# A change to a kernel

A Trainium2 kernel in Tile for eight cores. Each change is traced through the code before it is run; then its result is given, and at the end why.

## The reference

~~~python
import numpy as np
import jax
import jax.numpy as jnp
def _softmax(x, axis=-1):
    return jax.nn.softmax(x, axis=axis)
def _gelu(x):
    return jax.nn.gelu(x, approximate=True)
def _silu(x):
    return jax.nn.silu(x)
def _sigmoid(x):
    return jax.nn.sigmoid(x)
def _layernorm(x, axis=-1, eps=1e-5):
    m = jnp.mean(x, axis=axis, keepdims=True)
    v = jnp.var(x, axis=axis, keepdims=True)
    return (x - m) / jnp.sqrt(v + eps)
def _scatter_add(tgt, idx, src, axis=0):
    return tgt.at[idx].add(src)
def _segment_sum(src, seg, n):
    return jax.ops.segment_sum(src, seg, n)
kernel_name = 'mk_rec_standalone_d1_rec_c7bc2d'
def setup_float32(seed: int = 0):
    np.random.seed(seed)
    _w = jnp.asarray
    def _rec_inputs():
        import jax
        import jax.numpy as jnp
        _rk = jax.random.key(0)
        r_xi = -0.00246261 + 1.0015 * jax.random.normal(jax.random.fold_in(_rk, 1), (1024, 39, 16), jnp.float32)
        r_xj = -0.00224831 + 0.998178 * jax.random.normal(jax.random.fold_in(_rk, 2), (1024, 39, 16), jnp.float32)
        return r_xi, r_xj
    r_xi, r_xj = _rec_inputs()
    def _L0_rec_setup():
        import jax, jax.numpy as jnp
        import numpy as np
        B, F0, F1, E, C = (256, 39, 39, 16, 1)
        _ROWS, _COLS = np.tril_indices(F1, k=-1)
        I = _ROWS.shape[0]
        BN_EPS = 1e-05
        key = jax.random.key(0)
        k1, k2, k3 = jax.random.split(key, 3)
        xi = jax.random.normal(k1, (B, F0, E), dtype=jnp.float32)
        xj = jax.random.normal(k2, (B, F1, E), dtype=jnp.float32)
        bound = float(np.sqrt(6.0 / (E + E)))
        W = jax.random.uniform(k3, (C, E, E), dtype=jnp.float32, minval=-bound, maxval=bound)
        gamma = jnp.ones((I,), dtype=jnp.float32)
        beta = jnp.zeros((I,), dtype=jnp.float32)
        return {'xi': xi, 'xj': xj, 'W': W, 'gamma': gamma, 'beta': beta}
    _L0_rec_all = _L0_rec_setup()
    _L0_rec_in = {k: v for k, v in _L0_rec_all.items() if k in ('W', 'gamma', 'beta', )}
    del _L0_rec_all
    return {
        "r_xi": r_xi,
        "r_xj": r_xj,
        "L0_rec_W": _L0_rec_in["W"],
        "L0_rec_gamma": _L0_rec_in["gamma"],
        "L0_rec_beta": _L0_rec_in["beta"],
    }
def reference_float32(r_xi, r_xj, L0_rec_W, L0_rec_gamma, L0_rec_beta):
    import jax
    import jax.numpy as jnp
    def _L0_rec_ref(xi, xj, W, gamma, beta):
        import jax, jax.numpy as jnp
        import numpy as np
        B, F0, F1, E, C = (256, 39, 39, 16, 1)
        _ROWS, _COLS = np.tril_indices(F1, k=-1)
        I = _ROWS.shape[0]
        BN_EPS = 1e-05
        rows = jnp.asarray(_ROWS)
        cols = jnp.asarray(_COLS)
        cross = xj[:, rows, :, None] * xi[:, cols, None, :]
        mean = jnp.mean(cross, axis=(0, 2, 3), keepdims=True)
        var = jnp.mean(jnp.square(cross - mean), axis=(0, 2, 3), keepdims=True)
        normed = (cross - mean) * jax.lax.rsqrt(var + BN_EPS)
        normed = normed * gamma[None, :, None, None] + beta[None, :, None, None]
        out = normed[:, :, None, :, :] * W[None, None, :, :, :]
        return jnp.transpose(out, (0, 2, 1, 3, 4))
    y = _L0_rec_ref(r_xi, r_xj, L0_rec_W, L0_rec_gamma, L0_rec_beta)
    return y
def setup_inputs():
    return {k: jnp.asarray(v).astype(jnp.bfloat16) for k, v in setup_float32(0).items()}
def reference(**inputs):
    out = reference_float32(**{k: v.astype(jnp.float32) for k, v in inputs.items()})
    return jax.tree.map(lambda v: v.astype(jnp.bfloat16), out)
~~~

## The kernel

This version passes the check below.

~~~python
from concourse import bass, mybir
from concourse.libnrt import get_dma_mask_from_physical, logical_to_physical_core_id
from concourse.replica_groups import PhysicalAddress
FP = mybir.dt.float32
BF = mybir.dt.bfloat16
ACTF = mybir.ActivationFunctionType
OP = mybir.AluOpType
AX = mybir.AxisListType
F, E = 39, 16
NP = F * (F - 1) // 2
EE = E * E
NB = 1024
GROUPS = [list(range(8))]
CH = 12
NORM = ("vvv", "vvaa", "vvaaa", "vavava")
R1 = F - 1
ARMS = 128
EPS = 1e-5
EARLY = 4
ARRIVAL = ((1,), (2, 4), (3, 5), (6, 7))
def sem_of(n):
    return ((0, 1, 2, 2), False) if n == 0 else ((0, 0, 1, 1), True) if n == 1 else ((0, 1, 2, 2), True)
def input_shard_spec():
    b = (("core_a", "core_b", "hbm"), None, None)
    return {"r_xi": b, "r_xj": b}
def tri(r):
    return r * (r - 1) // 2
def segments(i0, i1):
    out = []
    for r in range(F - 1, 0, -1):
        a, b = max(i0, tri(r)), min(i1, tri(r + 1))
        if a < b:
            out.append((r, a - tri(r), b - tri(r), a))
    return out
def steps():
    sizes, left = [], NP
    for n in (3, 4, 5, 6, 7, 8, 9, 10, 11):
        sizes.append(n)
        left -= n
    while left:
        sizes.append(min(CH, left))
        left -= sizes[-1]
    out, top = [], NP
    for n in sizes:
        out.append((top - n, top))
        top -= n
    return out
def popcount(m):
    return bin(m).count("1")
def kernel(tc, ins, outs):
    nc = tc.nc
    xi, xj, w = ins["r_xi"], ins["r_xj"], ins["L0_rec_W"]
    gamma, beta = ins["L0_rec_gamma"], ins["L0_rec_beta"]
    out = outs[0]
    o = out[:, 0].rearrange("b i d e -> b (i d e)")
    with (
        tc.sbuf_pool(name="const", bufs=1) as cp,
        tc.sbuf_pool(name="work", bufs=2) as wp,
        tc.sbuf_pool(name="recv", bufs=3) as rp,
        tc.psum_pool(name="ps", bufs=2) as pp,
    ):
        plan = steps()
        e0 = plan[EARLY - 1][0] - tri(R1)
        ne = R1 - e0
        xi_t = cp.tile([128, R1, E], BF, name="xi_t")
        xj_t = cp.tile([128, F, E], BF, name="xj_t")
        w_t = cp.tile([128, E, E], BF, name="w_t")
        g_t = cp.tile([128, NP], BF, name="g_t")
        b_t = cp.tile([128, NP], BF, name="b_t")
        gb_c = cp.tile([ne, 2], BF, name="gb_c")
        nc.sync.dma_start(out=xi_t[:, e0:R1], in_=xi[:, e0:R1])
        nc.scalar.dma_start(out=xj_t[:, R1:F], in_=xj[:, R1:F])
        nc.sync.dma_start(out=xi_t[:, 0:e0], in_=xi[:, 0:e0])
        nc.gpsimd.dma_start(out=gb_c[:, 0:1], in_=gamma[NP - ne : NP].unsqueeze(1))
        nc.gpsimd.dma_start(out=gb_c[:, 1:2], in_=beta[NP - ne : NP].unsqueeze(1))
        nc.sync.dma_start(out=xj_t[:, 0:R1], in_=xj[:, 0:R1])
        nc.sync.dma_start(out=w_t[:], in_=w[0].partition_broadcast(128))
        pid = nc.sync.partition_id()
        is0 = pid == 0
        def behind(inst, first):
            tc.add_manual_dep(
                inst.ins, first.ins.name,
                mybir.DependencyInfo(mybir.DependencyClass.NoSync, mybir.DependencyReason.DATA),
                reason="order of the first steps",
            )
            return inst
        last = {}
        def next_on(eng, inst):
            if eng in last:
                behind(inst, last[eng])
            last[eng] = inst
            return inst
        ident = cp.tile([F, F], FP, name="ident")
        nc.gpsimd.memset(ident[:], 0.0)
        nc.gpsimd.affine_select(
            out=ident[:], in_=ident[:], pattern=[[-1, F]], base=0,
            channel_multiplier=1, compare_op=OP.not_equal, fill=1.0,
        )
        warm = cp.tile([128, 1], FP, name="warm")
        nc.vector.memset(warm[:], 1.0)
        next_on("a", nc.scalar.activation(warm[:], warm[:], ACTF.Sqrt))
        eps = cp.tile([128, 1], FP, name="eps")
        nc.vector.memset(eps[:], EPS)
        ones = cp.tile([ne, 1], FP, name="ones")
        nc.vector.memset(ones[:], 1.0)
        dg = cp.tile([ne, 2, ne], FP, name="dg")
        db = cp.tile([ne, 2, ne], FP, name="db")
        nc.vector.memset(db[:, 0], 0.0)
        share = 1.0 / (NB * EE)
        xjes = {}
        def expand(r):
            x = wp.tile([128, E, E], BF, name="xje", bufs=3)
            inst = nc.scalar.activation(x[:], xj_t[:, r].unsqueeze(2).broadcast_to([128, E, E]), ACTF.Copy)
            xjes[r] = x
            return next_on("a", inst) if r == R1 else behind(inst, last["a"])
        half = ne // 2
        sq1 = cp.tile([128, ne + 1, E], FP, name="sq1")
        q1 = cp.tile([128, ne + 1], FP, name="q1")
        part1 = cp.tile([ne, 2], FP, name="part1")
        every1 = cp.tile([ne, 8, 2], FP, name="every1")
        late = xi_t[:, e0 + half : R1]
        next_on("v", nc.vector.tensor_tensor(sq1[:, half:ne], late, late, OP.mult))
        next_on("a", nc.scalar.activation(sq1[:, 0:half], xi_t[:, e0 : e0 + half], ACTF.Square))
        next_on("v", nc.vector.tensor_reduce(q1[:, half:ne], sq1[:, half:ne], axis=AX.X, op=OP.add))
        next_on("a", nc.scalar.activation(sq1[:, ne], xj_t[:, R1], ACTF.Square, accum_out=q1[:, ne:]))
        next_on("v", nc.vector.tensor_reduce(q1[:, 0:half], sq1[:, 0:half], axis=AX.X, op=OP.add))
        gram = pp.tile([ne, E], FP, name="gram", bufs=1)
        for e in range(E):
            next_on("p", nc.tensor.matmul(
                gram[:], lhsT=xi_t[:, e0:R1, e], rhs=xj_t[:, R1], start=e == 0, stop=e == E - 1
            ))
        expand(R1)
        gram_sum = cp.tile([ne, E], FP, name="gram_sum")
        next_on("a", nc.scalar.activation(gram_sum[:], gram[:], ACTF.Copy, scale=share, accum_out=part1[:, 0:1]))
        q_ps = pp.tile([ne, 1], FP, name="q_ps", bufs=1)
        next_on("p", nc.tensor.matmul(q_ps[:], lhsT=q1[:, 0:ne], rhs=q1[:, ne:], start=True, stop=True))
        next_on("v", nc.vector.tensor_scalar(part1[:, 1:2], q_ps[:], -share, None, OP.mult))
        part = cp.tile([R1, 2, F], FP, name="part")
        every = cp.tile([R1, 8, 2, F], FP, name="every")
        with tc.collective(replica_groups=GROUPS, shared_outs=[every1[:]], sems=1) as means:
            inc = means.remote_dma_broadcast_einops(
                every1[:], part1[:], remote_sem=means.sems[0], repeat="R p a -> S p R a"
            )
            means.wait_inc(means.sems[0], inc, acquire=[every1[:]])
        raws, done = {}, {}
        def raw(n):
            i0, i1 = plan[n]
            p = wp.tile([128, CH, E, E], BF, name="raw", bufs=3)
            for r, c0, c1, i in segments(i0, i1):
                if r not in xjes:
                    expand(r)
                a, m = i - i0, c1 - c0
                inst = nc.vector.tensor_tensor(
                    p[:, a : a + m],
                    xjes[r][:].unsqueeze(1).broadcast_to([128, m, E, E]),
                    xi_t[:, c0:c1].unsqueeze(2).broadcast_to([128, m, E, E]), OP.mult,
                )
                if n < EARLY:
                    next_on("v", inst)
                else:
                    behind(inst, done[n - 1])
            raws[n] = p
        sq = cp.tile([128, 2, F, E], FP, name="sq")
        sum_xi = cp.tile([128, R1], FP, name="sum_xi")
        m_ps = [pp.tile([R1, F], FP, name=f"m_ps{k}", bufs=1) for k in range(2)]
        def fold(name, x):
            h8 = cp.tile([128, F, 8], FP, name=f"{name}8")
            h4 = cp.tile([128, F, 4], FP, name=f"{name}4")
            n = x.shape[1]
            next_on("g", nc.gpsimd.tensor_tensor(h8[:, 0:n], x[:, :, 0:8], x[:, :, 8:16], OP.add))
            next_on("g", nc.gpsimd.tensor_tensor(h4[:, 0:n], h8[:, 0:n, 0:4], h8[:, 0:n, 4:8], OP.add))
            return [h4[:, 0:n, d] for d in range(4)]
        def mean_matmul(k, left, right):
            pairs = [(x, y) for x in left for y in right]
            for n, (x, y) in enumerate(pairs):
                next_on("p", nc.tensor.matmul(
                    m_ps[k][:], lhsT=x, rhs=y, start=n == 0, stop=n == len(pairs) - 1
                ))
        def put_part(k):
            next_on("v", nc.vector.tensor_scalar(part[:, k], m_ps[k][:], share, None, OP.mult))
        next_on("a", nc.scalar.activation(sq[:, 1], xj_t[:], ACTF.Square))
        mid = R1 // 2
        next_on("a", nc.scalar.activation(sq[:, 0, 0:mid], xi_t[:, 0:mid], ACTF.Square))
        xj_parts = fold("xj", xj_t[:])
        qj_parts = fold("qj", sq[:, 1])
        raw(0)
        for k, d in enumerate((dg[:, 0], db[:, 1])):
            next_on("v", nc.vector.tensor_tensor(
                d, ident[0:ne, 0:ne], gb_c[:, k : k + 1].broadcast_to([ne, ne]), OP.mult
            ))
        st_ps = [pp.tile([128, 2, ne], FP, name=f"st_ps{k}", bufs=1) for k in range(2)]
        for st in st_ps:
            next_on("p", nc.tensor.matmul(
                st[:], lhsT=ones[:].broadcast_to([ne, 128]), rhs=db[:], start=True, stop=False
            ))
        col = cp.tile([ne, 3], FP, name="col")
        next_on("v", nc.vector.tensor_reduce(
            col[:, 0:2], every1[:].rearrange("p r a -> p a r"), axis=AX.X, op=OP.add
        ))
        mean, neg_ex2, rstd = (col[:, k : k + 1] for k in range(3))
        next_on("a", nc.scalar.activation(rstd, mean, ACTF.Abs, scale=mean, bias=neg_ex2))
        next_on("a", nc.scalar.activation(rstd, rstd, ACTF.Sqrt, bias=eps[0:ne]))
        next_on("a", nc.scalar.dma_start(out=g_t[:], in_=gamma[:].partition_broadcast(128)))
        next_on("a", nc.scalar.dma_start(out=b_t[:], in_=beta[:].partition_broadcast(128)))
        next_on("a", nc.scalar.activation(sq[:, 0, mid:R1], xi_t[:, mid:], ACTF.Square))
        next_on("v", nc.vector.tensor_scalar(dg[:, 1], dg[:, 0], mean, -1.0, OP.mult, OP.mult))
        raw(1)
        next_on("v", nc.vector.reciprocal(rstd, rstd))
        for st in st_ps:
            next_on("p", nc.tensor.matmul(
                st[:], lhsT=rstd.broadcast_to([ne, 128]), rhs=dg[:], start=False, stop=True
            ))
        raw(2)
        st1 = cp.tile([128, 2, ne], FP, name="st1")
        next_on("a", nc.scalar.activation(st1[:], st_ps[1][:], ACTF.Copy))
        scales, exchanged = {}, []
        tot = cp.tile([R1, 2, F], FP, name="tot")
        def all_rows():
            nc.vector.tensor_reduce(
                tot[:], every[:].rearrange("p r a f -> p a f r"), axis=AX.X, op=OP.add
            )
            v = cp.tile([R1, F], FP, name="v")
            nc.vector.tensor_tensor(v[:], tot[:, 0], tot[:, 0], OP.mult)
            nc.vector.tensor_tensor(v[:], tot[:, 1], v[:], OP.subtract)
            nc.vector.tensor_scalar(v[:], v[:], 0.0, EPS, OP.max, OP.add)
            nc.scalar.activation(v[:], v[:], ACTF.Sqrt)
            nc.vector.reciprocal(tot[:, 1], v[:])
        def prepare(r):
            if r in scales:
                return
            i = tri(r)
            bc = pp.tile([128, 2, F], FP, name="bc")
            for k in range(2):
                nc.tensor.matmul(
                    bc[:, k], lhsT=tot[:, k, r : r + 1].broadcast_to([R1, 128]), rhs=ident[0:R1], start=True, stop=True
                )
            s = wp.tile([128, F], FP, name="s", bufs=3)
            t = wp.tile([128, F], FP, name="t", bufs=3)
            nc.vector.tensor_tensor(s[:, 0:r], bc[:, 1, 0:r], g_t[:, i : i + r], OP.mult)
            nc.vector.tensor_tensor(t[:, 0:r], bc[:, 0, 0:r], s[:, 0:r], OP.mult)
            nc.vector.tensor_tensor(t[:, 0:r], b_t[:, i : i + r], t[:, 0:r], OP.subtract)
            scales[r] = s, t
        def compute(n):
            i0, i1 = plan[n]
            c = i1 - i0
            if n not in raws:
                raw(n)
            p = raws.pop(n)
            ch = wp.tile([128, CH, E, E], BF, name="ch", bufs=3)
            for r, c0, c1, i in segments(i0, i1):
                if n < EARLY:
                    s, t, first = st1[:, 0], st1[:, 1], e0
                else:
                    prepare(r)
                    (s, t), first = scales[r], 0
                for q in range(c1 - c0):
                    x = p[:, i - i0 + q]
                    k = c0 + q - first
                    sc, bi = s[:, k : k + 1], t[:, k : k + 1]
                    if n < len(NORM) and NORM[n][i - i0 + q] == "v":
                        if n == 0:
                            sc, bi = st_ps[0][:, 0, k : k + 1], st_ps[0][:, 1, k : k + 1]
                        inst = nc.vector.tensor_scalar(x, x, sc, bi, OP.mult, OP.add)
                        if n < EARLY:
                            next_on("v", inst)
                    else:
                        inst = nc.scalar.activation(x, x, ACTF.Identity, scale=sc, bias=bi)
                        if n < EARLY:
                            next_on("a", inst)
            for a, m in ((0, 2), (2, 1)) if n == 0 else ((0, c),):
                done[n] = nc.vector.tensor_tensor(
                    ch[:, a : a + m], p[:, a : a + m], w_t[:].unsqueeze(1).broadcast_to([128, m, E, E]), OP.mult
                )
                if n < EARLY:
                    next_on("v", done[n])
            chunks[n] = ch[:, 0:c].rearrange("p i d e -> p (i d e)")
        def store_own(n):
            i0, i1 = plan[n]
            nc.sync.dma_start(out=o[0:128, i0 * EE : i1 * EE], in_=chunks[n], cond=is0)
        def store(n, groups=range(len(ARRIVAL))):
            i0, i1 = plan[n]
            rows = o[:, i0 * EE : i1 * EE].rearrange("(k p) f -> p k f", p=128)
            for k in groups:
                g = ARRIVAL[k]
                step = g[1] - g[0] if len(g) > 1 else 1
                nc.sync.dma_start(out=rows[:, g[0] : g[-1] + 1 : step], in_=received[n][k], cond=is0)
        def send(n):
            i0, i1 = plan[n]
            fs = (i1 - i0) * EE
            rcs = [
                rp.tile([128, len(g), CH * EE], BF, name=f"rc{k}")[:, :, 0:fs] for k, g in enumerate(ARRIVAL)
            ]
            sem, local = sem_of(n)
            arrivals = max(sem) + 1
            with tc.collective(
                replica_groups=GROUPS, shared_outs=rcs, sems=arrivals + local,
                alternate_barrier_sems=True, stream=f"s{n % 2}",
            ) as cc:
                cc.wait_entry_barrier(synchronizes=rcs)
                for arm in tc.SwitchCoreId([mybir.EngineType.Pool], n=ARMS):
                    node = arm.node_id_4
                    me = arm.logical % 8
                    cores = [logical_to_physical_core_id(arm.logical - me + k, node) for k in range(8)]
                    if me:
                        pa = PhysicalAddress.from_phys(cores[0], node_id=node)
                        for k, g in enumerate(ARRIVAL):
                            if me in g:
                                mask = get_dma_mask_from_physical(arm.pa.phys, cores[0])
                                far = local and popcount(mask) == 8
                                sent = cc.remote_dma(
                                    rcs[k][:, g.index(me)], chunks[n], remote_sem=cc.sems[sem[k]],
                                    local_sem=cc.sems[arrivals] if far else None,
                                    pid=pa.pnc, routing_id=pa.rid,
                                    dma_engine_mask=mask,
                                )
                                if n == 2:
                                    behind(sent, exchanged[0])
                                if far:
                                    cc.wait_inc(
                                        cc.sems[arrivals], 8, acquire_for_writing=[chunks[n]],
                                        block_collective=n >= len(plan) - 2,
                                    )
                    else:
                        for m in range(arrivals):
                            mine = [k for k in range(len(ARRIVAL)) if sem[k] == m]
                            inc = sum(
                                popcount(get_dma_mask_from_physical(cores[j], arm.pa.phys))
                                for k in mine for j in ARRIVAL[k]
                            )
                            cc.wait_inc(cc.sems[m], inc, acquire=[rcs[k] for k in mine])
            received[n] = rcs
        chunks, received = {}, {}
        compute(0)
        store_own(0)
        send(0)
        qi_parts = fold("qi", sq[:, 0, 0:R1])
        mean_matmul(1, qi_parts, qj_parts)
        store(0, (0,))
        with tc.collective(replica_groups=GROUPS, shared_outs=[every[:]], sems=1, stream="all") as all_means:
            all_means.wait_entry_barrier(synchronizes=[every[:]])
        compute(1)
        store_own(1)
        store(0, (1,))
        send(1)
        next_on("v", nc.vector.tensor_reduce(sum_xi[:], xi_t[:], axis=AX.X, op=OP.add))
        mean_matmul(0, [sum_xi[:]], xj_parts)
        compute(2)
        put_part(0)
        put_part(1)
        store_own(2)
        inc = all_means.remote_dma_broadcast_einops(
            every[:], part[:], remote_sem=all_means.sems[0], repeat="R p a f -> S p R a f"
        )
        all_means.wait_inc(all_means.sems[0], inc, acquire=[every[:]])
        exchanged.append(all_means.last_trigger)
        store(0, (2, 3))
        send(2)
        compute(3)
        store(1, (0, 1))
        store_own(3)
        store(1, (2, 3))
        send(3)
        all_rows()
        for n in range(EARLY, len(plan)):
            compute(n)
            store(n - 2, (0, 1, 2, 3) if n == EARLY else (0, 1))
            store_own(n)
            if n > EARLY:
                store(n - 2, (2, 3))
            send(n)
        store(len(plan) - 2)
        store(len(plan) - 1)
~~~

## The check

Each version is built for the chip and then run in the instruction-level simulator with its race detector on. The run must end, and the outputs must be finite and agree with the reference within bounds. A version can fail by a data race, a semaphore race, a deadlock, NaN or inf, wrong values, a read of memory that it has not written, or a refusal by the build. The simulator fills memory that was never written with NaN and refuses most reads of bytes that still belong to an earlier tile. Tile gives a tile its slot at its first write; tiles of one tag take their slots in the order in which the code first writes them, while other ready work may be reordered; a deadlock over slots is found when the kernel is built.

## Change 1, to the kernel above

~~~diff
--- before.py
+++ after.py
@@ -99,8 +99,6 @@
         warm = cp.tile([128, 1], FP, name="warm")
         nc.vector.memset(warm[:], 1.0)
         next_on("a", nc.scalar.activation(warm[:], warm[:], ACTF.Sqrt))
-        eps = cp.tile([128, 1], FP, name="eps")
-        nc.vector.memset(eps[:], EPS)
         ones = cp.tile([ne, 1], FP, name="ones")
         nc.vector.memset(ones[:], 1.0)
         dg = cp.tile([ne, 2, ne], FP, name="dg")
@@ -134,7 +132,7 @@
         next_on("a", nc.scalar.activation(gram_sum[:], gram[:], ACTF.Copy, scale=share, accum_out=part1[:, 0:1]))
         q_ps = pp.tile([ne, 1], FP, name="q_ps", bufs=1)
         next_on("p", nc.tensor.matmul(q_ps[:], lhsT=q1[:, 0:ne], rhs=q1[:, ne:], start=True, stop=True))
-        next_on("v", nc.vector.tensor_scalar(part1[:, 1:2], q_ps[:], -share, None, OP.mult))
+        next_on("v", nc.vector.tensor_scalar(part1[:, 1:2], q_ps[:], -share, -EPS / 8, OP.mult, OP.add))
         part = cp.tile([R1, 2, F], FP, name="part")
         every = cp.tile([R1, 8, 2, F], FP, name="every")
         with tc.collective(replica_groups=GROUPS, shared_outs=[every1[:]], sems=1) as means:
@@ -182,7 +180,6 @@
         mid = R1 // 2
         next_on("a", nc.scalar.activation(sq[:, 0, 0:mid], xi_t[:, 0:mid], ACTF.Square))
         xj_parts = fold("xj", xj_t[:])
-        qj_parts = fold("qj", sq[:, 1])
         raw(0)
         for k, d in enumerate((dg[:, 0], db[:, 1])):
             next_on("v", nc.vector.tensor_tensor(
@@ -198,14 +195,14 @@
             col[:, 0:2], every1[:].rearrange("p r a -> p a r"), axis=AX.X, op=OP.add
         ))
         mean, neg_ex2, rstd = (col[:, k : k + 1] for k in range(3))
-        next_on("a", nc.scalar.activation(rstd, mean, ACTF.Abs, scale=mean, bias=neg_ex2))
-        next_on("a", nc.scalar.activation(rstd, rstd, ACTF.Sqrt, bias=eps[0:ne]))
+        next_on("v", nc.vector.tensor_scalar(rstd, mean, mean, neg_ex2, OP.mult, OP.add))
+        next_on("g", nc.gpsimd.tensor_scalar(rstd, rstd, EPS, -0.5, OP.abs_max, OP.pow))
+        qj_parts = fold("qj", sq[:, 1])
         next_on("a", nc.scalar.dma_start(out=g_t[:], in_=gamma[:].partition_broadcast(128)))
         next_on("a", nc.scalar.dma_start(out=b_t[:], in_=beta[:].partition_broadcast(128)))
         next_on("a", nc.scalar.activation(sq[:, 0, mid:R1], xi_t[:, mid:], ACTF.Square))
         next_on("v", nc.vector.tensor_scalar(dg[:, 1], dg[:, 0], mean, -1.0, OP.mult, OP.mult))
         raw(1)
-        next_on("v", nc.vector.reciprocal(rstd, rstd))
         for st in st_ps:
             next_on("p", nc.tensor.matmul(
                 st[:], lhsT=rstd.broadcast_to([ne, 128]), rhs=dg[:], start=False, stop=True
~~~

### Trace

1. The diff, hunk by hunk.
 - Hunk 1 removes the const tile `eps`, [128, 1] fp32, and its memset.
 - Hunk 2 gives the write of `part1[:, 1:2]` a second immediate: `-share, -EPS / 8, OP.mult, OP.add`.
 - Hunk 3 removes `fold("qj", sq[:, 1])` from before `raw(0)`.
 - Hunk 4 replaces the two ScalarE activations on `rstd` (Abs, then Sqrt) by a VectorE `tensor_scalar` and a GpSimd `tensor_scalar` with `abs_max` and `pow`, and puts the fold after them.
 - Hunk 4 also drops `nc.vector.reciprocal(rstd, rstd)`. No PSUM bank, semaphore or pool tag is added.

2. Does anything still name `eps`? Its one reader was the Sqrt with `bias=eps[0:ne]`, which is removed. `all_rows` uses the Python constant `EPS` as an immediate, and its Sqrt has no bias tile. No name dangles.

3. Arithmetic of the early statistics. The plan starts 3, 4, 5, 6, so `EARLY` steps cover 18 pairs, with `ne` = 18 and `e0` = 20. Each core sends -share·q - EPS/8. `every1` is [18, 8, 2], and the reduce over r sums eight copies, so `neg_ex2` = -E[x²] - EPS. The constant is counted exactly 8 times, matching the eight-core group.

4. The new VectorE line computes `mean * mean + neg_ex2` = mean² - E[x²] - EPS = -(var + EPS). Both pointer scalars are fp32 columns of `col` on partitions 0 to 17, and the input is in the same quadrant. The Trainium skill's VectorE scalar operand rule asks only that two pointer scalars share a dtype, which holds.

5. The GpSimd line: does `pow` see a negative base? `abs_max` with EPS gives max(|-(var + EPS)|, EPS) = var + EPS, and never less than EPS. Raising that to -0.5 gives 1/sqrt(var + EPS), which is what Abs, Sqrt with bias and reciprocal produced. Had `abs_max` meant the absolute value of a plain maximum, the result would be a constant; the name reads as a maximum of magnitudes, and the Trainium skill does not define it. The base stays positive, so no NaN follows.

6. Operand legality on GpSimd. `rstd` is `col[:, 2:3]`, in SBUF, input and output alike, fp32, with immediate scalars. The PSUM prohibition for GpSimd is not touched. The changed `part1` line reads `q_ps` from PSUM, but on VectorE with one tensor input.

7. Is `rstd` written before it is read? VectorE writes `col[:, 2:3]`, GpSimd rewrites it in place, and then the TensorE matmuls read `lhsT=rstd.broadcast_to([ne, 128])`. All three touch one tile, so Tile derives the cross-engine semaphores. The removed reciprocal leaves no reader expecting sqrt: `rstd` appears next only in the two `st` matmuls.

8. Can the Pool queue jam? The chain "g" is now xj fold (two adds), rstd, qj fold (two adds), qi fold (two adds). The rstd waits on VectorE, which waits on `every1` from `means`. The send and `wait_inc` of `means` stand earlier in the code and depend on `part1`, not on either fold. `part1` needs `gram`, `q_ps` and `q1`, from TensorE, ScalarE and VectorE; none reads a GpSimd fold. So no core withholds its send behind the rstd, and the cycle does not form.

9. Does the late fold starve another reader? `qj_parts` is first used in `mean_matmul(1, qi_parts, qj_parts)`, after `send(0)`. The new definition precedes it, and `fold("qi", ...)` still follows it on "g". Its input `sq[:, 1]` is written by a ScalarE Square issued before. In chain "p" the `st` matmuls precede these products and need `rstd`, which precedes the qj fold: a consistent order.

10. ScalarE loses two links, so `next_on` now ties the gamma load behind the half Square of `xi_t`. Neither load needs `rstd`. `expand` still finds `last["a"]`. On VectorE the order is reduce, rstd step, `dg[:, 1]`, `raw(1)`; `dg[:, 1]` needs only `dg[:, 0]` and `mean`. No edge points backward.

11. PSUM accumulation in `st_ps`: the opening matmul has `start=True, stop=False` and the closing one `start=False, stop=True`, each tile with its own bank. The scale is gamma·rstd and the bias is beta - gamma·mean·rstd, as before.

12. Weighing: no step leads to a failure. The riskiest new access is the in-place GpSimd rewrite of `rstd` between VectorE and TensorE, closed by Tile's tracking on `col`; a residual risk is that the build or simulator treats `abs_max` or `pow` on GpSimd differently. The forecast is a pass.

Verdict before the run: it passes the check (chance of passing: 87 in 100).

### Result

The version was refused by the build.

~~~text
AssertionError: tensor_scalar on nc.gpsimd: op0=abs_max and op1=pow must each be one of bypass, add, subtract, mult, max, min, is_equal, is_gt, is_ge, is_le, is_lt, the Pool engine's TENSOR_SCALAR op set (neuron-cc: NCC_IXCG966 "Instruction engine check failed (Pool)"; a bit-vector op pair is a Vector-engine-only form there, NCC_IBIR766). not_equal and the bit-vector ops run on nc.vector.tensor_scalar; divide, pow, mod and abs_max on neither engine's tensor_scalar
~~~

## Trying a fix

The message refuses `nc.gpsimd.tensor_scalar(rstd, rstd, EPS, -0.5, OP.abs_max, OP.pow)`: neither op is in the Pool set, and moving the line to `nc.vector` would not help, since the message bars both there too. Hunk 4 of the change brought it in; step 12 of the trace named this only as a residual risk. The incoming `rstd` is mean² - E[x²] - EPS = -(var + EPS). The repair must supply a positive base and its inverse square root from legal ops. Pool can form max(-1·rstd, EPS) with `mult` and `max`, ScalarE takes `Sqrt` without a bias tile, as `all_rows` does, and the VectorE reciprocal returns after `raw(1)`. Thus `eps` stays removed, EPS stays in `part1`, and the late fold stays behind the Pool step. No other `tensor_scalar` printed uses `abs_max` or `pow`.

~~~diff
--- before.py
+++ after.py
@@ -197,5 +197,6 @@
         mean, neg_ex2, rstd = (col[:, k : k + 1] for k in range(3))
         next_on("v", nc.vector.tensor_scalar(rstd, mean, mean, neg_ex2, OP.mult, OP.add))
-        next_on("g", nc.gpsimd.tensor_scalar(rstd, rstd, EPS, -0.5, OP.abs_max, OP.pow))
+        next_on("g", nc.gpsimd.tensor_scalar(rstd, rstd, -1.0, EPS, OP.mult, OP.max))
+        next_on("a", nc.scalar.activation(rstd, rstd, ACTF.Sqrt))
         qj_parts = fold("qj", sq[:, 1])
         next_on("a", nc.scalar.dma_start(out=g_t[:], in_=gamma[:].partition_broadcast(128)))
@@ -204,4 +205,5 @@
         next_on("v", nc.vector.tensor_scalar(dg[:, 1], dg[:, 0], mean, -1.0, OP.mult, OP.mult))
         raw(1)
+        next_on("v", nc.vector.reciprocal(rstd, rstd))
         for st in st_ps:
             next_on("p", nc.tensor.matmul(
~~~

Both Pool ops are now in the printed set, and the result is 1/sqrt(max(var + EPS, EPS)). The Sqrt and the reciprocal stand where the passing kernel had them, so the chains "a", "v" and "p" keep an order that closed no cycle. No tile or bank is added. The new risks are the extra Pool step on `col` and a second fault hidden by the build's refusal, such as in the moved fold; both look small. Chance of passing: 90 in 100.

The patched version passed the check.

The pass confirms that `mult` and `max` are legal in this Pool `tensor_scalar`, and that `Sqrt` and the reciprocal give outputs within bounds; the patched version was not run on a chip. The patch cures the fault. It gives up the part of the change that took ScalarE and the reciprocal out of the `rstd` chain. The Pool step could go too: `ACTF.Sqrt` with `scale=-1.0` would negate, without the clamp. No run tested that, or either hunk alone.

## Why change 1 failed

The deciding rule comes from the build's assertion: each op of a `tensor_scalar` must be in the op set of the engine that runs it. The refusal needs no data and no schedule. Before the change the inverse square root was split between ScalarE activations and a VectorE reciprocal, so no `tensor_scalar` had to raise to a power or take a magnitude.

On a chip. The build refuses this version, so no program exists and nothing reaches a chip.

The trace in hindsight. Step 6 went wrong. Under "Operand legality on GpSimd" it checked only memory and dtype: "`rstd` is `col[:, 2:3]`, in SBUF, input and output alike, fp32, with immediate scalars." It never asked whether the engine has the two ops, so the legality of the operands stood in for the legality of the instruction.

Step 5 settled what `abs_max` and `pow` would compute and carried on as if a meaning implied support. Step 12 named the doubt, "treats `abs_max` or `pow` on GpSimd differently", yet ranked the access order first and forecast a pass.

The printed code gave a warning: apart from the `memset` and `affine_select` that build `ident`, its only other GpSimd arithmetic is the `OP.add` in `fold`, and no other line uses `pow` or `abs_max` on any engine. That shows an untested use; the exact set comes from the message.

Steps 3 and 4 hold: the patched version keeps the share of EPS in `part1` and the VectorE line, and it passes. The run showed no second fault.

To carry over. When a change moves arithmetic to another engine or introduces an `OP` the passing kernel does not use there, check each op of the instruction against that engine's supported set for that instruction, separately from operand memory and dtype. For `tensor_scalar`, the message excludes `divide`, `pow`, `mod` and `abs_max` on both GpSimd and VectorE.
